# A change to a kernel

A Trainium2 kernel in Tile for eight cores. Each change is traced through the code before it is run; then its result is given, and at the end why.

## The inputs

From the reference program:

~~~python
kernel_name = 'mk_seq_preln_d2_jaxref_r4_a160ed'
~~~

The reference program's inputs, by name, type and shape, before any split over the cores:

~~~text
L0_attn_x: bfloat16 [2, 2048, 256]
L0_attn_Wqkv: bfloat16 [768, 256]
L0_attn_Wproj: bfloat16 [256, 256]
L0_attn_bproj: bfloat16 [256]
L0_ffn_gate_w: bfloat16 [8, 256]
L0_ffn_w1: bfloat16 [8, 256, 256]
L0_ffn_w3: bfloat16 [8, 256, 256]
L0_ffn_w2: bfloat16 [8, 256, 256]
L1_attn_Wq: bfloat16 [256, 256]
L1_attn_Wk: bfloat16 [256, 256]
L1_attn_Wv: bfloat16 [256, 256]
L1_attn_Wo: bfloat16 [256, 256]
L1_ffn_centroid: bfloat16 [8, 256]
L1_ffn_Wg: bfloat16 [8, 256, 684]
L1_ffn_bg: bfloat16 [8, 684]
L1_ffn_W1: bfloat16 [8, 256, 684]
L1_ffn_b1: bfloat16 [8, 684]
L1_ffn_W2: bfloat16 [8, 684, 256]
L1_ffn_b2: bfloat16 [8, 256]
~~~

## The kernel

This version passes the check below. Parts that the changes do not touch are left out, as marked.

~~~python
import math
import ml_dtypes
import numpy as np
from concourse import mybir
BF = mybir.dt.bfloat16
F32 = mybir.dt.float32
U32 = mybir.dt.uint32
AF = mybir.ActivationFunctionType
OP = mybir.AluOpType
AX = mybir.AxisListType
ALL = [list(range(8))]
CORES = ("core_a", "core_b", "hbm")
def input_shard_spec():
    return {
        "L0_attn_x": (None, CORES, None),
        "L0_ffn_w1": (CORES, None, None),
        "L0_ffn_w3": (CORES, None, None),
        "L0_ffn_w2": (CORES, None, None),
        "L1_attn_Wq": (CORES, None),
        "L1_attn_Wk": (CORES, None),
        "L1_attn_Wv": (CORES, None),
        "L1_attn_Wo": (CORES, None),
    }
def _consts():
    r = np.arange(128)
    ident = np.eye(128)
    same = (r[:, None] // 16) == (r[None, :] // 16)
# ... lines 28 to 34 left out
    iota = np.tile(np.arange(8.0)[None, :], (128, 1))
# ... lines 36 to 40 left out
def kernel(tc, ins, outs):
    nc = tc.nc
    V, S, G, T, Y = nc.vector, nc.scalar, nc.gpsimd, nc.tensor, nc.sync
# ... lines 44 to 46 left out
    cf_d = nc.inline_tensor(cf_np, name="cf_table")
    from contextlib import ExitStack
    with ExitStack() as es:
        cp = es.enter_context(tc.sbuf_pool(name="const", bufs=1))
# ... lines 51 to 55 left out
        ET = mybir.EngineType
        es.enter_context(tc.manual_schedule(engines={ET.PE, ET.Activation, ET.DVE, ET.Pool}))
        rot = [0]
        def pm(shape, dt, name):
            rot[0] = (rot[0] + 1) % 3
            return px(shape, dt, name) if rot[0] == 2 else pg(shape, dt, name)
        def pg(shape, dt, name):
            return pp.tile(shape, dt, name=name, tag="gu", bufs=2)
        def px(shape, dt, name):
            return pp.tile(shape, dt, name=name, tag="x", bufs=1)
        def psc(shape, dt, name):
            return pp.tile(shape, dt, name=name, tag="sc", bufs=2)
        xin = l0.tile([128, 4, 256], BF, name="xin")
        Y.dma_start(out=xin[:], in_=ins["L0_attn_x"].rearrange("b (i p) d -> p (b i) d", p=128))
        cb = cp.tile([128, 264], BF, name="cb")
        S.dma_start(out=cb[:], in_=cb_d[:, :])
        rows = l0.tile([1, 256], BF, name="rows")
        S.dma_start(out=rows[:], in_=ins["L0_attn_bproj"][:].rearrange("(o d) -> o d", o=1))
        wl = l0.tile([128, 3, 2, 256], BF, name="wl")
        wqkv = l0.tile([128, 6, 256], BF, name="wqkv", tag="wqkv")
        cf = cp.tile([128, cf_np.shape[1]], F32, name="cf")
# ... lines 77 to 81 left out
        wa = l0.tile([128, 256], BF, name="wa")
        for m, nm in enumerate(("Wq", "Wk", "Wv", "Wo")):
            Y.dma_start(out=wa[32 * m:32 * m + 32, :], in_=ins["L1_attn_" + nm][:, :])
        wpr = l0.tile([128, 2, 256], BF, name="wpr")
        Y.dma_start(out=wpr[:], in_=ins["L0_attn_Wproj"].rearrange("(c p) d -> p c d", p=128))
        gc = cp.tile([16, 256], BF, name="gc")
        Y.dma_start(out=gc[0:8, :], in_=ins["L0_ffn_gate_w"][:, :])
        Y.dma_start(out=gc[8:16, :], in_=ins["L1_ffn_centroid"][:, :])
        brow = cp.tile([128, 128], BF, name="brow")
# ... lines 91 to 94 left out
        b2r = cp.tile([8, 256], BF, name="b2r")
# ... lines 96 to 106 left out
        onesb = cp.tile([1, 128], BF, name="onesb")
        V.memset(onesb[:], 1.0)
        vext = l0.tile([128, 4, 2, 129], BF, name="vext")
        V.memset(vext[:, :, :, 128:129], 1.0)
        vmes, kmes, kall, vall = [], [], [], []
        for b in range(2):
            vmes.append(cp.tile([128, 2, 16, 17], BF, name=f"vme{b}"))
            kmes.append([cp.tile([128, 256], BF, name=f"kme0{g}") for g in range(2)] if b == 0 else [cp.tile([128, 512], BF, name="kme1")])
            kall.append([cp.tile([128, 8, 256], BF, name=f"ka0{g}") for g in range(2)] if b == 0 else [cp.tile([128, 8, 512], BF, name="ka1")])
            vall.append(cp.tile([128, 8, 544], BF, name=f"va{b}"))
            V.memset(vmes[b][:, :, :, 16:17], 1.0)
        def keys(b, g):
            return kall[0][g][:] if b == 0 else kall[1][0][:].rearrange("p r (g t) -> p r g t", g=2)[:, :, g]
        wg = cp.tile([128, 2, 43 * 128], BF, name="wg")
        wu = cp.tile([128, 2, 43 * 128], BF, name="wu")
        def load_gu():
            for c in range(2):
                for w, nm in ((wg, "L1_ffn_Wg"), (wu, "L1_ffn_W1")):
                    for h in range(2):
                        Y.dma_start(out=w[:, c, h * 2736:(h + 1) * 2736].rearrange("p (e h) -> p e h", e=4),
                                    in_=ins[nm][4 * h:4 * h + 4, c * 128:(c + 1) * 128, :].rearrange("e p h -> p e h"))
        span = [(684 * e // 128, (684 * e + 683) // 128) for e in range(8)]
        need = [b // 4 for _, b in span]
        last_q = (43 - 1) // 4
        x1 = cp.tile([128, 4, 256], F32, name="x1")
        x2 = cp.tile([128, 4, 256], F32, name="x2")
        neglead, lead1 = cf[:, 181:182], cf[:, 182:183]
        EPS = 1e-6
        def ln(src, n, tag):
            st = sp.tile([128, n, 6], F32, name="st", tag="st" + tag)
            mv = sp.tile([128, n, 2], F32, name="mv", tag="mv" + tag)
            for t in range(n):
                V.bn_stats(st[:, t], src(t))
            for t in range(n):
                V.bn_aggr(mv[:, t], st[:, t])
            rs = sp.tile([128, n], F32, name="rs", tag="rs" + tag)
            ve = sp.tile([128, n], F32, name="ve", tag="ve" + tag)
            V.tensor_scalar(ve[:], mv[:, :, 1], 1e-5, None, op0=OP.add)
            G.tensor_tensor(rs[:], ve[:], eneg[:, :n], op=OP.pow)
            return mv, rs
        def pw(src, n, tag):
            o = sp.tile([128, n], F32, name="pw", tag="pw" + tag)
            G.tensor_tensor(o[:], src, epos[:, :n], op=OP.pow)
            return o
        def top2(lg, tag):
            m8 = sp.tile([128, 8], F32, name="m8", tag="m8" + tag)
            i8 = sp.tile([128, 8], U32, name="i8", tag="i8" + tag)
            f8 = sp.tile([128, 2], F32, name="f8", tag="f8" + tag)
            V.max(m8[:], lg)
            V.max_index(i8[:], m8[:], lg)
            V.tensor_copy(f8[:], i8[:, 0:2])
            return m8, f8
        def weights(dst, f8, th, half):
            w01 = sp.tile([128, 2], F32, name="w01", tag="w01")
            V.tensor_scalar(w01[:, 0:1], th[:], 0.5 * half, 0.5 * half, op0=OP.mult, op1=OP.add)
            V.tensor_scalar(w01[:, 1:2], th[:], -0.5 * half, 0.5 * half, op0=OP.mult, op1=OP.add)
            t1 = sp.tile([128, 8], F32, name="t1", tag="t1")
            t2 = sp.tile([128, 8], F32, name="t2", tag="t2")
            V.tensor_scalar(t1[:], iota8, f8[:, 0:1], w01[:, 0:1], op0=OP.is_equal, op1=OP.mult)
            V.tensor_scalar(t2[:], iota8, f8[:, 1:2], w01[:, 1:2], op0=OP.is_equal, op1=OP.mult)
            V.tensor_add(dst, t1[:], t2[:])
        def bcast(dst, src):
            with tc.collective(replica_groups=ALL, shared_outs=[dst[:]], sems=1) as cc:
                (r0,) = cc.sems
                n = cc.remote_dma_broadcast_einops(dst[:], src, remote_sem=r0, repeat="R p f -> S p R f")
                cc.wait_inc(r0, n, acquire=[dst[:]])
        wqkvT = l0.tile([128, 2, 768], BF, name="wqkvT")
        xnTs = [l0.tile([128, 2, 256], BF, name=f"xnT{b}") for b in range(2)]
        wmA = l0.tile([128, 1024], BF, name="wmA")
        wmB = l0.tile([128, 768], BF, name="wmB")
        wallA = cp.tile([128, 8, 1024], BF, name="wallA", tag="wallA")
        wallB = cp.tile([128, 8, 768], BF, name="wallB", tag="wallB")
        mv, rs = ln(lambda t: xin[:, t], 4, "a")
        tpw = pm([128, 2, 2, 2, 128], BF, "tpw")
        for k in range(2):
# ... lines 182 to 186 left out
        xn = l0.tile([128, 4, 256], BF, name="xn")
# ... lines 188 to 206 left out
        phk = l0.tile([128, 4, 256], BF, name="phk")
        kvss = [l0.tile([128, 2, 17], F32, name=f"kvs{b}") for b in range(2)]
        kvas = [l0.tile([128, 8, 34], F32, name=f"kva{b}") for b in range(2)]
# ... lines 210 to 218 left out
        def q_mm(b):
            qp = (psc if b else pm)([128, 2, 256], F32, "qp")
            qps.append(qp)
            for g in range(2):
                for c in range(2):
                    T.matmul(qp[:, g], wqkvT[:, c, g * 128:(g + 1) * 128], xnTs[b][:, c], start=(c == 0), stop=(c == 1))
        def key_exp(b):
            ek = l0.tile([128, 2, 256], BF, name="ek", bufs=2)
            S.activation(ek[:], kvps[b][:, :, 0:256], AF.Exp)
            S.copy(vext[:, 2 * b:2 * b + 2, :, 0:128], kvps[b][:, :, 256:512].rearrange("p i (g m) -> p i g m", g=2))
            return ek
        def key_min(ek):
            V.tensor_scalar(ek[:], ek[:], 1.0, None, op0=OP.min)
        def key_phi(b, ek):
            V.scalar_tensor_tensor(phk[:, 2 * b:2 * b + 2], kvps[b][:, :, 0:256], 0.0, ek[:], op0=OP.max, op1=OP.add)
        def sums_mm(b):
            kp = pm([128, 2, 129], F32, "kp")
            for g in range(2):
                for i in range(2):
                    T.matmul(kp[:, g], phk[:, 2 * b + i, g * 128:(g + 1) * 128], vext[:, 2 * b + i, g], start=(i == 0), stop=(i == 1))
            return kp
        def sums(b, kp):
            km = l0.tile([128, 2, 8, 16], BF, name="km", bufs=2)
            V.tensor_mul(km[:], kp[:, :, 0:128].rearrange("p g (h m) -> p g h m", h=8), mask8.unsqueeze(1).unsqueeze(3).to_broadcast([128, 2, 8, 16]))
            V.tensor_reduce(kvss[b][:, :, 0:16], km[:].rearrange("p g h m -> p g m h"), axis=AX.X, op=OP.add)
            V.tensor_copy(kvss[b][:, :, 16:17], kp[:, :, 128:129])
            bcast(kvas[b], kvss[b][:].rearrange("p a b -> p (a b)"))
        def q_exp(b):
            eq = l0.tile([128, 2, 256], BF, name="eq", tag=f"eq{b}")
            S.activation(eq[:], qps[b][:], AF.Exp)
            return eq
        def q_phi(b, eq):
            qT = l0.tile([128, 2, 256], BF, name=f"qT{b}")
            qTs.append(qT)
            V.tensor_scalar(eq[:], eq[:], 1.0, None, op0=OP.min)
            V.scalar_tensor_tensor(qT[:], qps[b][:], 0.0, eq[:], op0=OP.max, op1=OP.add)
        def kv_recv(b):
            kvr = l0.tile([128, 2, 17], F32, name="kvr", bufs=2)
            V.tensor_reduce(kvr[:].rearrange("p a b -> p (a b)"), kvas[b][:].rearrange("p r f -> p f r"), axis=AX.X, op=OP.add)
            kvbd = l0.tile([128, 2, 8, 17], BF, name="kvbd", bufs=2)
            V.tensor_mul(kvbd[:], kvr[:].unsqueeze(2).to_broadcast([128, 2, 8, 17]),
                         mask8.unsqueeze(1).unsqueeze(3).to_broadcast([128, 2, 8, 17]))
            kvbds.append(kvbd)
# ... lines 262 to 274 left out
        bb = pm([128, 256], F32, "bb")
        T.matmul(bb[:], onesb[0:1, 0:128], rows[0:1, :], start=True, stop=True)
        bbs = l0.tile([128, 256], BF, name="bbs")
        S.copy(bbs[:], bb[:])
# ... lines 279 to 290 left out
        wprT = l0.tile([128, 2, 256], BF, name="wprT")
# ... lines 292 to 296 left out
        gcT = cp.tile([128, 2, 16], BF, name="gcT")
# ... lines 298 to 301 left out
        def out0(b):
            ops = psc([128, 2, 512], F32, "ops")
            for i in range(2):
                for g in range(2):
                    t = 2 * b + i
                    T.matmul(ops[:, i, g * 136:(g + 1) * 136], qTs[b][:, g, i * 128:(i + 1) * 128], kvbds[b][:, g].rearrange("p h m -> p (h m)"), start=(g == 0), stop=(g == 1), skip_group_check=True)
            yield
            o17 = ops[:, :, 0:272].rearrange("p i (h m) -> p i h m", m=17)
            den = sp.tile([128, 2, 16], F32, name="den")
            V.tensor_scalar(den[:], o17[:, :, :, 16], 1e-6, None, op0=OP.add)
            V.reciprocal(den[:], den[:])
            oa = l0.tile([128, 2, 16, 16], BF, name="oa", bufs=2)
# ... lines 314 to 320 left out
            oT = l0.tile([128, 2, 2, 128], BF, name="oT", bufs=2)
# ... lines 322 to 329 left out
        we0 = cp.tile([128, 4, 8], F32, name="we0")
        x2Ts = {"late": False}
        def moe0_head(b):
            mv, rs = ln(lambda t: x1[:, 2 * b + t], 2, "b")
            yield
            xms = []
            for i in range(2):
                xm = wp.tile([128, 256], BF, name="xm", bufs=2)
# ... lines 338 to 340 left out
            x2T = wp.tile([128, 2, 256], BF, name="x2T", bufs=2)
# ... lines 342 to 348 left out
        def moe0_route(b):
# ... lines 350 to 356 left out
            m8 = sp.tile([128, 2, 8], F32, name="rm8")
            i8 = sp.tile([128, 2, 8], U32, name="ri8")
            f8 = sp.tile([128, 2, 2], F32, name="rf8")
            dif = sp.tile([128, 2], F32, name="rdif")
# ... lines 361 to 367 left out
            th = sp.tile([128, 2], F32, name="rth")
            S.activation(th[:], dif[:], AF.Tanh, scale=0.5)
            yield
            w = sp.tile([128, 2, 2], F32, name="rw")
            V.tensor_scalar(w[:, 0], th[:], 0.5 * half, 0.5 * half, op0=OP.mult, op1=OP.add)
            V.tensor_scalar(w[:, 1], th[:], -0.5 * half, 0.5 * half, op0=OP.mult, op1=OP.add)
            tk = sp.tile([128, 2, 2, 8], F32, name="rtk")
# ... lines 375 to 379 left out
        def moe0_gu(b, e, defer=False):
# ... lines 381 to 386 left out
            sg = l0.tile([128, 2, 256], BF, name="sg", bufs=2)
            S.activation(sg[:], gu[:, 0], AF.Silu)
            def product():
                hh = wp.tile([128, 2, 256], BF, name="hh", bufs=3)
                V.tensor_mul(hh[:], sg[:], gu[:, 1])
                return hh
            return product if defer else product()
        def moe0_dn(b, e, hh, alloc):
            dp = alloc([128, 2, 256], F32, "dp")
            for i in range(2):
                for f in range(2):
                    T.matmul(dp[:, i], hh[:, f, i * 128:(i + 1) * 128], wallB[:, e, f * 256:(f + 1) * 256], start=(f == 0), stop=(f == 1))
            if alloc is not px and (b == 1 or e < 6):
                ys = l0.tile([128, 2, 256], BF, name="ys", bufs=2)
# ... lines 401 to 407 left out
        EARLY = 3
        lk = {"x": None, "g": None}
        def moe0_late(b):
            x2T = x2Ts[b]
            def dn(e, hh):
                lk["x"] = "A"
                dp = px([128, 2, 256], F32, "dp")
                for i in range(2):
                    for f in range(2):
                        T.matmul(dp[:, i], hh[:, f, i * 128:(i + 1) * 128], wallB[:, e, f * 256:(f + 1) * 256], start=(f == 0), stop=(f == 1))
                    yield 262
                lk["x"] = None
                for i in range(2):
                    t = 2 * b + i
                    V.scalar_tensor_tensor(x1[:, t], dp[:, i], we0[:, t, e:e + 1], x1[:, t], op0=OP.mult, op1=OP.add)
            prev = None
            for e in range(EARLY, 8):
                gu = []
                lk["g"] = "A"
                for k in range(2):
                    gp = pg([128, 2, 256], F32, "g0")
                    for f in range(2):
                        for c in range(2):
                            T.matmul(gp[:, f], wallA[:, e, k * 512 + c * 256 + f * 128:k * 512 + c * 256 + f * 128 + 128], x2T[:, c], start=(c == 0), stop=(c == 1))
                        if f == 0:
                            if k == 1:
                                th = wp.tile([128, 2, 256], BF, name="th0", bufs=2)
# ... lines 435 to 437 left out
                    if k == 1:
                        ga = wp.tile([128, 2, 256], BF, name="ga0", bufs=2)
                        V.scalar_tensor_tensor(ga[:], th[:], 1.0, gu[0][:], op0=OP.add, op1=OP.mult)
                        hh = wp.tile([128, 2, 256], BF, name="hh", bufs=3)
                        V.scalar_tensor_tensor(hh[:], ga[:], 0.5, gu[1][:], op0=OP.mult, op1=OP.mult)
                        lk["g"] = None
                    yield 262
                if prev is not None:
                    yield from dn(e - 1, prev)
                prev = hh
            yield
            yield
            yield from dn(7, prev)
            x2Ts["late"] = True
            yield
        waT = cp.tile([128, 2, 4, 256], BF, name="waT")
        qpad = cp.tile([128, 2, 2, 4, 256], BF, name="qpad")
        qss = []
        qwait = [False]
        def prep(b):
            st = sp.tile([128, 2, 6], F32, name="pst")
            mv = sp.tile([128, 2, 2], F32, name="pmv")
            for i in range(2):
                V.bn_stats(st[:, i], x1[:, 2 * b + i])
            for i in range(2):
                V.bn_aggr(mv[:, i], st[:, i])
            rs = sp.tile([128, 2], F32, name="prs")
            V.tensor_scalar(rs[:], mv[:, :, 1], 1e-5, None, op0=OP.add)
# ... lines 466 to 468 left out
            spt = wp.tile([128, 2, 256], F32, name="spt", bufs=1)
            ss = sp.tile([128, 2], F32, name="ss")
            sqj = wp.tile([128, 256], BF, name="sqj", bufs=1)
            for i in range(2):
                V.tensor_scalar(spt[:, i], x1[:, 2 * b + i], mv[:, i, 0:1], rs[:, i:i + 1], op0=OP.subtract, op1=OP.mult)
                V.tensor_scalar(spt[:, i], spt[:, i], -8.0, 8.0, op0=OP.max, op1=OP.min)
                if b == 0:
                    S.activation(sqj[:, 1:256], spt[:, i, 1:256], AF.Square, accum_out=ss[:, i:i + 1])
                else:
                    V.scalar_tensor_tensor(sqj[:, 1:256], spt[:, i, 1:256], 1.0, spt[:, i, 1:256], op0=OP.mult, op1=OP.mult, accum_out=ss[:, i:i + 1])
            yield
            rt3 = sp.tile([128, 3, 2], F32, name="rt3")
# ... lines 481 to 488 left out
            z = sp.tile([128, 2], F32, name="z")
            w_ = sp.tile([128, 2], F32, name="w_")
            V.tensor_scalar(z[:], rt3[:, 0], 1.0 + EPS, None, op0=OP.max)
            V.tensor_add(w_[:], z[:], rt3[:, 1])
            lnw = sp.tile([128, 2], F32, name="lnw")
            d0 = sp.tile([128, 2], F32, name="d0")
            dn = sp.tile([128, 2], F32, name="dn")
# ... lines 496 to 502 left out
            fv = sp.tile([128, 2], F32, name="fv")
            V.scalar_tensor_tensor(fv[:], lnw[:], 0.001, dn[:], op0=OP.max, op1=OP.mult)
            vb = wp.tile([128, 2, 256], BF, name="vb")
# ... lines 506 to 509 left out
            vT = wp.tile([128, 2, 256], BF, name="vT")
# ... lines 511 to 516 left out
            def projmm(which):
                pr = pm([128, 2, 256], F32, "pr")
                for g in range(2):
                    for c in range(2):
                        T.matmul(pr[:, g], waT[:, c, which, g * 128:(g + 1) * 128], vT[:, c], start=(c == 0), stop=(c == 1))
                return pr
            def proj(which, pr=None):
                cl = wp.tile([128, 2, 256], BF, name="cl", bufs=2)
                pr = pr or projmm(which)
                V.tensor_scalar(cl[:], pr[:], lo5, hi5, op0=OP.max, op1=OP.min)
                sq = wp.tile([128, 2, 256], BF, name="sq", bufs=2)
                V.tensor_mul(sq[:], cl[:], cl[:])
                return cl, sq
            def vproj():
                vp = pm([128, 2, 256], F32, "vp")
                for i in range(2):
                    for c in range(2):
                        T.matmul(vp[:, i], vT[:, c, i * 128:(i + 1) * 128], waT[:, c, 2], start=(c == 0), stop=(c == 1))
                return vp
            def vfin(vp, cpy):
                cpy(vmes[b][:, :, :, 0:16], vp[:].rearrange("p i (h m) -> p i h m", h=16))
                bcast(vall[b], vmes[b][:].rearrange("p a b c -> p (a b c)"))
            qs = wp.tile([128, 2, 256], BF, name="qs", bufs=2)
            qss.append(qs)
            if b == 0:
                def mm(dst, which, g):
                    for c in range(2):
                        T.matmul(dst, waT[:, c, which, g * 128:(g + 1) * 128], vT[:, c], start=(c == 0), stop=(c == 1))
                def clip(pr, shape, tags):
                    cl = wp.tile(shape, BF, name="clh", tag=tags[0], bufs=2)
                    V.tensor_scalar(cl[:], pr[:], lo5, hi5, op0=OP.max, op1=OP.min)
                    sq = wp.tile(shape, BF, name="sqh", tag=tags[1], bufs=2)
                    return cl, sq
                def lead(sq, shape, alloc, tag):
                    sm = alloc(shape, F32, "sm")
                    T.matmul(sm[:], bsum, sq[:], start=True, stop=True)
                    x0 = wp.tile(shape, BF, name="x0h", tag=tag, bufs=2)
                    S.activation(x0[:], sm[:], AF.Sqrt, bias=xb1)
                    return x0
                def kfin(g, x0, cl):
                    V.scalar_tensor_tensor(kmes[0][g][:], x0, neglead, cl, op0=OP.mult, op1=OP.add)
                    bcast(kall[0][g], kmes[0][g][:])
                def qfin(g, x0, cl):
                    V.scalar_tensor_tensor(qs[:, g], x0, lead1, cl, op0=OP.mult, op1=OP.add)
                    for p_ in range(4):
                        V.tensor_scalar(qpad[:, 0, g, p_], qs[:, g], par[p_], None, op0=OP.mult)
# ... lines 563 to 584 left out
            xe = wp.tile([128, 2, 2, 8, 16], BF, name="xe", bufs=1)
            V.memset(xe[:], 0.0)
            def roots(sq, sign):
                lk["x"] = "A"
                sm = px([128, 2, 2, 8], F32, "smt")
                for i in range(2):
                    for g in range(2):
                        T.matmul(sm[:, i, g], sq[:, g, i * 128:(i + 1) * 128], hsum, start=True, stop=True)
                yield
                sr = sp.tile([128, 32], F32, name="sr")
# ... lines 595 to 620 left out
            yield
            yield from roots(sqk, -1.0)
            V.tensor_add(kmes[1][0][:].rearrange("p (a b) -> p a b", a=2), roots_out[0][:], clk[:])
            bcast(kall[1][0], kmes[1][0][:])
            qwait[0] = True
            yield
            qwait[0] = False
            yield from roots(sqq, 1.0)
            V.tensor_add(qs[:], roots_out[1][:], clq[:])
            yield
# ... lines 631 to 633 left out
        def drain(it):
            for _ in it:
                pass
        def chain(*its):
            for it in its:
                yield from it
        bcol = cp.tile([128, 2, 43], BF, name="bcol")
        bcolf = cp.tile([128, 2, 43], F32, name="bcolf")
        csqb = cp.tile([128, 8], F32, name="csqb")
        def late_consts():
# ... lines 644 to 652 left out
            csq = sp.tile([16, 1], F32, name="csq")
            cj = wp.tile([16, 256], BF, name="cj")
            V.scalar_tensor_tensor(cj[:], gc[:], 1.0, gc[:], op0=OP.mult, op1=OP.mult, accum_out=csq[:])
            cdg = sp.tile([16, 16], F32, name="cdg")
# ... lines 657 to 659 left out
            cq_p = pm([128, 16], F32, "cq_p")
            T.matmul(cq_p[:], onesf[0:16, :], cdg[:], start=True, stop=True)
            yield
            V.tensor_copy(csqb[:], cq_p[:, 8:16])
            lk["x"] = lk["g"] = None
            yield
        def idle(n):
            for _ in range(n):
                yield
        def wat_copies():
            wat = wallB[:, :, 512:768].rearrange("p r (c m e) -> p c m r e", c=2, m=4)
            for c in range(2):
                for m in range(4):
                    G.tensor_copy(waT[:, c, m].rearrange("p (r e) -> p r e", r=8), wat[:, c, m])
                yield
# ... lines 675 to 697 left out
        for k, _ in enumerate(p0):
# ... lines 699 to 703 left out
            if k in (0, 1, 2):
                f_.append(moe0_gu(1, k, True))
            if k in (2, 3, 6):
                h_.append(f_[len(h_)]())
            if k in (8, 9):
                for e in ((0, 1) if k == 8 else (2,)):
                    moe0_dn(1, e, h_[e], psc if e == 2 else pm)
        e0.close()
        wqs = ExitStack()
        wq = wqs.enter_context(tc.sbuf_pool(name="work1", bufs=2, reuse_waits="tile"))
        wds = {}
        def load_wd():
            for h, es_ in enumerate(((0, 1, 3, 4), (2, 5, 6, 7))):
                n = sum(span[e][1] - span[e][0] + 1 for e in es_)
                wd = cp.tile([128, n, 256], BF, name=f"wd{h}", tag=("wallB", "wallA")[h])
# ... lines 719 to 742 left out
        def gate_gu():
            V.memset(wg[:, :, 5472:5504], 0.0)
            V.memset(wu[:, :, 5472:5504], 0.0)
            for w in (wg, wu):
                for c in range(2):
                    for h in range(2):
                        V.tensor_copy(w[0:1, c, h * 2736:h * 2736 + 1], vall[0][0:1, 0, 0:1])
            load_gu()
        cond = []
        def flag():
            mx = sp.tile([128, 5], F32, name="mx")
            for k, kt in enumerate(kmes[0] + kmes[1]):
                V.tensor_reduce(mx[:, k:k + 1], kt[:], axis=AX.X, op=OP.min)
                yield from idle(1)
            for b in range(2):
                V.tensor_reduce(mx[:, 3 + b:4 + b], qss[b][:].rearrange("p a b -> p (a b)"), axis=AX.X, op=OP.max)
                yield from idle(1)
            m2 = sp.tile([128, 2], F32, name="m2")
            V.tensor_reduce(m2[:, 0:1], mx[:, 0:3], axis=AX.X, op=OP.min)
            V.tensor_reduce(m2[:, 1:2], mx[:, 3:5], axis=AX.X, op=OP.max)
            fl = cp.tile([128, 8, 2], F32, name="fl")
# ... lines 764 to 766 left out
            fm = sp.tile([128, 2], BF, name="fm")
            V.tensor_reduce(fm[:, 0:1], fl[:, :, 0], axis=AX.X, op=OP.min)
            V.tensor_reduce(fm[:, 1:2], fl[:, :, 1], axis=AX.X, op=OP.max)
            yield
# ... lines 771 to 774 left out
            f2_ = sp.tile([1, 2], F32, name="f2_")
            V.tensor_reduce(f2_[:, 0:1], ft[:, 0], axis=AX.X, op=OP.min)
            V.tensor_reduce(f2_[:, 1:2], ft[:, 1], axis=AX.X, op=OP.max)
            V.tensor_scalar(f2_[:, 0:1], f2_[:, 0:1], -1.0, f2_[:, 1:2], op0=OP.mult, op1=OP.mult)
            V.tensor_scalar(f2_[:, 0:1], f2_[:, 0:1], 80.0, None, op0=OP.is_gt)
            bad = cp.tile([1, 1], mybir.dt.int32, name="bad")
# ... lines 781 to 787 left out
        def emit_scores(s):
            blk, g, r, c = steps[s]
            b, i = blk // 2, blk % 2
            kk = keys(b, g)
            sc = psc([128, 2, 4, 128], F32, "scr")
            for j in range(2):
                T.matmul(sc[:, j], kk[64 * j:64 * j + 64, r, c * 128:(c + 1) * 128],
                         qpad[64 * j:64 * j + 64, b, g, :, i * 128:(i + 1) * 128], start=True, stop=True)
            scs[s] = sc
        def emit_exp(s):
            pt = wq.tile([128, 2, 4, 128], BF, name="pt", bufs=3 + 2)
            S.activation(pt[:].rearrange("p a b c -> p (a b c)"), scs.pop(s)[:].rearrange("p a b c -> p (a b c)"), AF.Exp, scale=0.25)
            pts[s] = pt
        def emit_av(s):
            blk, g, r, c = steps[s]
            first = s % 32 == 0
            last = s % 32 == 31
            if first:
                avs[blk] = pp.tile([128, 16, 17], F32, name="av", tag="av", bufs=1)
            av = avs[blk]
            vv = vall[blk // 2][:].rearrange("p r (c h m) -> p r c h m", c=2, h=16)
            pt = pts.pop(s)
            for j in range(2):
                for p_ in range(4):
                    h = 8 * g + 4 * j + p_
                    T.matmul(av[:, h], pt[:, j, p_], vv[:, r, c, h], start=first, stop=(r == 7 and c == 1), skip_group_check=True)
                    first = False
            if last:
                rec = sp.tile([128, 16], F32, name="rec")
                V.reciprocal(rec[:], av[:, :, 16])
                o_sb = wq.tile([128, 16, 16], BF, name="o_sb")
                V.tensor_mul(o_sb[:], av[:, :, 0:16], rec[:].unsqueeze(2).to_broadcast([128, 16, 16]))
                osb[blk] = o_sb
        info = {}
        def pro(t, gap=1, last=False):
            o_sb = osb[t]
            of = o_sb[:].rearrange("p h m -> p (h m)")
            tp = px([128, 2, 128], BF, "tpo2")
            lk["x"] = "P"
            for c in range(2):
                T.transpose(tp[:, c], of[:, c * 128:(c + 1) * 128], ident)
            oT = wq.tile([128, 2, 128], BF, name="oT2", bufs=1)
            V.tensor_copy(oT[:], tp[:])
            yield
            o2 = px([128, 256], F32, "o2")
            lk["x"] = "P"
            for c in range(2):
                T.matmul(o2[:], oT[:, c], waT[:, c, 3], start=(c == 0), stop=(c == 1))
            o2s = wq.tile([128, 256], F32, name="o2s", bufs=1)
            V.tensor_copy(o2s[:], o2[:])
            junk = wq.tile([128, 256], F32, name="junk", bufs=1)
            n2 = sp.tile([128, 1], F32, name="n2")
            V.scalar_tensor_tensor(junk[:, 1:256], o2s[:, 1:256], 1.0, o2s[:, 1:256], op0=OP.mult, op1=OP.mult, accum_out=n2[:])
            V.tensor_scalar(n2[:], n2[:], EPS, 25.0, op0=OP.add, op1=OP.min)
            vn = pw(n2[:], 1, "vn")
            ex = sp.tile([128, 1], F32, name="ex")
            G.tensor_tensor(ex[:], ee[:, 0:1], vn[:], op=OP.pow)
            yield
            yield from idle(gap)
            ri = sp.tile([128, 2], F32, name="ri")
            V.tensor_scalar(ri[:, 1:2], vn[:], 2.0, 2.0 * EPS, op0=OP.mult, op1=OP.add)
            V.reciprocal(ri[:, 1:2], ri[:, 1:2])
            yield
            V.reciprocal(ri[:, 0:1], ex[:])
            sh = sp.tile([128, 1], F32, name="sh")
            V.tensor_scalar(sh[:], ex[:], ri[:, 0:1], ri[:, 1:2], op0=OP.subtract, op1=OP.mult)
            V.tensor_scalar(o2s[:], o2s[:], sh[:], 8.0, op0=OP.mult, op1=OP.min)
            V.tensor_scalar(o2s[:], o2s[:], -8.0, None, op0=OP.max)
            s2 = sp.tile([128, 1], F32, name="s2")
            V.scalar_tensor_tensor(junk[:, 1:256], o2s[:, 1:256], 1.0, o2s[:, 1:256], op0=OP.mult, op1=OP.mult, accum_out=s2[:])
            V.tensor_scalar(s2[:], s2[:], 1.0, EPS, op0=OP.add, op1=OP.add)
            o20 = pw(s2[:], 1, "o20")
            V.tensor_add(x2[:, t, 1:256], o2s[:, 1:256], x1[:, t, 1:256])
            yield
            yield from idle(gap)
            V.tensor_add(x2[:, t, 0:1], o20[:], x1[:, t, 0:1])
            mv, rs = ln(lambda _: x2[:, t], 1, "d")
            yield
            yield from idle(gap)
            xm = wq.tile([128, 256], BF, name="xm2", bufs=1)
            V.tensor_scalar(xm[:], x2[:, t], mv[:, 0, 0:1], rs[:, 0:1], op0=OP.subtract, op1=OP.mult)
            yield
            yield from idle(gap)
            tp = px([128, 2, 128], BF, "tpm2")
            lk["x"] = "P"
            for c in range(2):
                T.transpose(tp[:, c], xm[:, c * 128:(c + 1) * 128], ident)
            x3T = wq.tile([128, 2, 128], BF, name="x3T")
            V.tensor_copy(x3T[:], tp[:])
            x3h = x3T
            if not last:
                x3h = wq.tile([128, 2, 128], BF, name="x3h")
                V.tensor_scalar(x3h[:], tp[:], 0.5, None, op0=OP.mult)
            xf = wq.tile([128, 256], F32, name="xf2", bufs=1)
            V.tensor_scalar(xf[:], x2[:, t], mv[:, 0, 0:1], rs[:, 0:1], op0=OP.subtract, op1=OP.mult)
            xsq = sp.tile([128, 1], F32, name="xsq")
            V.scalar_tensor_tensor(junk[:], xf[:], 1.0, xf[:], op0=OP.mult, op1=OP.mult, accum_out=xsq[:])
            we = sp.tile([128, 8], F32, name="we1")
            info[t] = (x3h, x3T, we, 1.0 if last else 2.0)
            yield
            lp = px([128, 8], F32, "lp2")
            lk["x"] = "P"
            for c in range(2):
                T.matmul(lp[:], x3T[:, c], gcT[:, c, 8:16], start=(c == 0), stop=(c == 1))
            d2 = sp.tile([128, 8], F32, name="d2")
            V.scalar_tensor_tensor(d2[:], lp[:], -2.0, csqb[:], op0=OP.mult, op1=OP.add)
            V.tensor_scalar(d2[:], d2[:], xsq[:], 1e-12, op0=OP.add, op1=OP.max)
            m8, f8 = top2(d2[:], "d")
            ds = pw(m8[:, 0:2], 2, "ds")
            yield
            yield
            dif = sp.tile([128, 1], F32, name="dif2")
            V.tensor_sub(dif[:], ds[:, 0:1], ds[:, 1:2])
            yield
            th = sp.tile([128, 1], F32, name="th")
            S.activation(th[:], dif[:], AF.Tanh, scale=0.5)
            yield
            weights(we[:], f8, th, 1.0)
            web = sp.tile([128, 8], BF, name="web")
            V.tensor_copy(web[:], we[:])
            yield
            wtp = px([8, 128], BF, "wtp")
            lk["x"] = "P"
            T.transpose(wtp[:], web[:], ident)
            weT = sp.tile([8, 128], BF, name="weT")
            V.tensor_copy(weT[:], wtp[:])
            yield
            bp = px([128, 256], F32, "bp")
            lk["x"] = "P"
            T.matmul(bp[:], weT[:], b2r[:], start=True, stop=True)
            V.tensor_add(x2[:, t], bp[:], x2[:, t])
            yield
        def chunks(q):
            return range(4 * q, min(4 * q + 4, 43))
        def gmm(dst, w, q, xT, ks=(0, 1, 2, 3)):
            for k, j in enumerate(chunks(q)):
                if k not in ks:
                    continue
                for c in range(2):
                    T.matmul(dst[:, k], w[:, c, 128 * j:128 * j + 128], xT[:, c], start=(c == 0), stop=(c == 1))
        def pav(shape, dt, name):
            return pp.tile(shape, dt, name=name, tag="av", bufs=1)
        def down_mm(e, st, alloc):
            return [dp for _, dp in down_part(e, st, alloc)][-1]
        def down_part(e, st, alloc):
            dp = alloc([128, 256], F32, "dp1")
            wd, base = wds[e]
            j0, j1 = span[e]
            for j in range(j0, j1 + 1):
                T.matmul(dp[:], st[j // 4][:, j % 4], wd[:, base + j - j0], start=(j == j0), stop=(j == j1))
                if j == j0 + 2:
                    yield 393, dp
            yield 131 * (j1 - j0 - 2), dp
        def down_add(t, e, dp):
            we = info[t][2]
            if e == 7:
                yms[t] = wq.tile([128, 256], BF, name="ym")
            V.scalar_tensor_tensor(yms[t][:] if e == 7 else x2[:, t], dp[:], we[:, e:e + 1], x2[:, t], op0=OP.mult, op1=OP.add)
        yms = {}
        def store(t):
            ym = yms[t]
            ya = wq.tile([128, 8, 256], BF, name="ya", bufs=1)
            bcast(ya, ym[:])
            ob = out[t // 2].rearrange("(r i p) d -> i p r d", r=8, i=2)
            Y.dma_start(out=ob[t % 2], in_=ya[:])
        f2 = "p a b -> p (a b)"
        use_act = [False]
        def moe1(t):
            x3h, x3T, we, _ = info[t]
            raw, st = {}, {}
            def gate(q, mul):
                gb, th, ub = raw.pop(q)
                n = len(chunks(q))
                ga = wq.tile([128, 4, 128], BF, name="ga1")
                V.scalar_tensor_tensor(ga[:, :n].rearrange(f2), th[:, :n].rearrange(f2), 1.0, gb[:, :n].rearrange(f2), op0=OP.add, op1=OP.mult)
                hh = wq.tile([128, 4, 128], BF, name="hh1", bufs=5)
                mul(hh[:, :n], ga[:, :n], ub[:, :n])
                st[q] = hh
            for h in range(2 * last_q + 7):
                q = h // 2
                if q <= last_q:
                    n, j = len(chunks(q)), 4 * q
                if h % 2 == 0 and q - 1 in raw:
                    th = wq.tile([128, 4, 128], BF, name="th1")
                    m = len(chunks(q - 1))
                    S.activation(th[:, :m], raw[q - 1][0][:, :m], AF.Tanh)
                    raw[q - 1][1] = th
                if h % 2 == 0:
                    if use_act[0] and q <= last_q:
                        yield from moe1_tail(t, q, st, lambda: gate(q - 1, V.tensor_mul))
                        return
                    if q <= last_q:
                        while lk["g"] is not None:
                            yield
                        lk["g"] = "M"
                        gp = pg([128, 4, 128], F32, "gp1")
                        gmm(gp, wg, q, x3h, (0, 1))
                        yield 264
                        gmm(gp, wg, q, x3h, (2, 3))
                        gb = wq.tile([128, 4, 128], BF, name="gb1")
                        lk["g"] = None
                        V.tensor_add(gb[:, :n], gp[:, :n], bcol[:, 0, j:j + n].unsqueeze(2).to_broadcast([128, n, 128]))
                        yield 132 * (n - 2)
                elif q <= last_q:
                    while lk["g"] is not None:
                        yield
                    lk["g"] = "M"
                    up = pg([128, 4, 128], F32, "up1")
                    gmm(up, wu, q, x3T, (0, 1))
                    yield 264
                    gmm(up, wu, q, x3T, (2, 3))
                    ub = wq.tile([128, 4, 128], BF, name="ub1")
                    lk["g"] = None
                    V.tensor_add(ub[:, :n], up[:, :n], bcol[:, 1, j:j + n].unsqueeze(2).to_broadcast([128, n, 128]))
                    raw[q] = [gb, None, ub]
                    yield 132 * (n - 2)
                if h % 2 and 1 <= q <= last_q + 1:
                    gate(q - 1, G.tensor_mul)
                if q > last_q:
                    yield 270
                for e in range(8):
                    if 2 * need[e] + 6 == h:
                        while lk["x"] is not None:
                            yield
                        lk["x"] = "M"
                        for c, dp in down_part(e, st, px):
                            yield c
                        down_add(t, e, dp)
                        lk["x"] = None
            yield
            store(t)
            yield
        rot3 = [0]
        swap = [False]
        entered = [False]
        full = [0]
        held, adds = [], []
        def flush(keep=0):
            while adds:
                down_add(*adds.pop(0))
            while len(held) > keep:
                st, p_, u_, sgs, tag = held.pop(0)
                if not isinstance(sgs, list):
                    n = len(chunks(p_))
                    hh = wq.tile([128, 4, 128], BF, name="hh4", tag=tag[0], bufs=tag[1])
                    V.tensor_mul(hh[:, :n], sgs[:, :n], u_[:, :n])
                    st[p_] = hh
                    continue
                hh = wq.tile([128, 4, 128], BF, name="hh2", bufs=6)
                for k, j in enumerate(chunks(p_)):
                    V.scalar_tensor_tensor(hh[:, k], u_[:, k], bcolf[:, 1, j:j + 1], sgs[k][:], op0=OP.add, op1=OP.mult)
                st[p_] = hh
        def moe1_tail(t, q0=0, st=None, before=None):
            x3h, x3T, we, gs = info[t]
            entered[0] = True
            st = {} if st is None else st
            rest_of = q0 > 0
            todo = [e for e in range(8) if 2 * need[e] + 6 >= 2 * q0]
            for q in range(q0, last_q + (4 if rest_of else 3)):
                nxt = None
                if q == q0 + 1 and before:
                    before()
                if q <= last_q:
                    rot3[0] += 1
                    if rot3[0] % 3 == 0:
                        g_, u_ = pg([128, 4, 128], F32, "gt1")[:], pg([128, 4, 128], F32, "ut1")[:]
                    else:
                        gu = psc([128, 2, 4, 128], F32, "gu1")
                        g_, u_ = gu[:, 0], gu[:, 1]
                    gmm(g_, wg, q, x3h)
                    gmm(u_, wu, q, x3T)
                    flush(1)
                    if (rest_of and not full[0] & 2) or (not rest_of and q % 2):
                        sg = wq.tile([128, 4, 128], BF, name="sg4", tag="th1")
                        ub = wq.tile([128, 4, 128], BF, name="ub4", tag="ub1")
                        for k, j in enumerate(chunks(q)):
                            S.activation(sg[:, k], g_[:, k], AF.Silu, bias=bcolf[:, 0, j:j + 1], scale=gs)
                        for k, j in enumerate(chunks(q)):
                            S.activation(ub[:, k], u_[:, k], AF.Identity, bias=bcolf[:, 1, j:j + 1])
                        nxt = (st, q, ub, sg, ("hh1", 5) if rest_of else ("hh2", 6))
                    sgs = []
                    for k, j in enumerate(chunks(q) if nxt is None else ()):
                        sg = wq.tile([128, 128], BF, name="sg1", tag=("th1", "gb1", "ub1", "ga1")[k])
                        S.activation(sg[:], g_[:, k], AF.Silu, bias=bcolf[:, 0, j:j + 1], scale=gs)
                        sgs.append(sg)
                    nxt = nxt or (st, q, u_, sgs, None)
                flush(0 if nxt is None or not rest_of else 1)
                if nxt:
                    held.append(nxt)
                while not full[0] & 1 and todo and need[todo[0]] + (3 if rest_of else 2) <= q:
                    while len(adds) > (1 if full[0] & 4 else 0):
                        down_add(*adds.pop(0))
                    e = todo.pop(0)
                    swap[0] = not swap[0]
                    adds.append((t, e, down_mm(e, st, px if swap[0] and full[0] & 4 else pav)))
                yield
            flush()
            store(t)
            yield
        N = len(steps)
        sideA = chain(moe0_late(1), prep(1), flag())
        sideB = chain(load_wd(), late_consts())
        pros, moes = [], []
        ended = set()
        def step_(key, it):
            try:
                return next(it)
            except StopIteration:
                ended.add(key)
        def free(me, banks="xg"):
            return all(lk[k] in (None, me) for k in banks)
        def advance(key, it, credit, must=""):
            while credit > 0 or any(lk[k] == key for k in must):
                c = step_(key, it)
                if c is None:
                    break
                credit -= c
            return credit
        def all_moes():
            for t in range(3):
                while t not in info:
                    yield
                yield
                yield from moe1(t)
        rest = all_moes()
        ca = cm = 0
        emit_scores(0)
        for s in range(N):
            if s + 1 < N:
                emit_scores(s + 1)
            emit_exp(s)
            if lk["x"] == "P":
                lk["x"] = None
            if s == 4:
                gate_gu()
            if s >= 2 and not (qwait[0] and s < 48):
                if free("A"):
                    ca = advance("A", sideA, min(ca, 0) + 650)
            if s >= 20 and x2Ts["late"] and free("B"):
                step_("B", sideB)
            if s >= 32 and s % 32 == 3 + 1:
                t = s // 32 - 1
                pros.append((t, pro(t)))
            for t, p in pros:
                if t not in ended and free("P", "x"):
                    step_(t, p)
            busy = any(t not in ended for t, _ in pros)
            cm = advance("M", rest, min(cm, 0) + (500 if s < 80 else 620), "xg")
            if s >= 3:
                emit_av(s - 3)
        for s in range(N - 3, N):
            emit_av(s)
        use_act[0] = True
        lk["x"] = None
        full[0] = 1
        while not entered[0]:
            next(rest)
        p = pro(3, 0, True)
        next(p)
        npro = 1
        full[0] = 0
        while 3 not in info:
            next(p)
            npro += 1
            if npro <= 5:
                full[0] = 3 if npro == 5 else 0
                next(rest, None)
        full[0] = 2
        next(p)
        pace = [3, 1, 1, 0, 1]
        for q, _ in enumerate(moe1_tail(3)):
            if q < 5:
                next(rest, None)
            for _ in range(pace[q] if q < 5 else 1):
                if step_(3, p) is None and 3 in ended:
                    full[0] |= 4
            next(rest, None)
        drain(p)
        drain(rest)
        drain(sideA)
        wqs.close()
        def exact(t):
            b, i = t // 2, t % 2
            mx = wq.tile([128, 16, 4], F32, name="mxs")
            mq = wq.tile([128, 16], BF, name="mq")
            for h in range(16):
                g, j, p_ = h // 8, h % 8 // 4, h % 4
                for u in range(4):
                    sm = psc([128, 2, 256], F32, "smx")
                    T.matmul(sm[:], qpad[64 * j:64 * j + 64, b, g, p_, i * 128:(i + 1) * 128], keys(b, g)[64 * j:64 * j + 64, 2 * u:2 * u + 2, :], start=True, stop=True)
                    V.tensor_reduce(mx[:, h, u:u + 1], sm[:].rearrange("p a b -> p (a b)"), axis=AX.X, op=OP.max)
            V.tensor_reduce(mq[:], mx[:], axis=AX.X, op=OP.max)
            tp = px([16, 128], BF, "tpmq")
            T.transpose(tp[:], mq[:], ident)
            nm = wq.tile([16, 16, 128], BF, name="nm")
            V.tensor_mul(nm[:], tp[:].unsqueeze(1).to_broadcast([16, 16, 128]), id16.unsqueeze(2).to_broadcast([16, 16, 128]))
            mb = wq.tile([128, 16, 128], BF, name="mb")
            for u in range(4):
                mp = pg([128, 4, 128], F32, "mp")
                T.matmul(mp[:], on16[:], nm[:, 4 * u:4 * u + 4], start=True, stop=True)
                V.tensor_copy(mb[:, 4 * u:4 * u + 4], mp[:])
            for s in range(32 * t, 32 * t + 32):
                emit_scores(s)
                sc, g = scs[s], steps[s][1]
                V.tensor_sub(sc[:].rearrange("p j q t -> p (j q) t"), sc[:].rearrange("p j q t -> p (j q) t"), mb[:, 8 * g:8 * g + 8])
                emit_exp(s)
                emit_av(s)
            drain(pro(t, 1, True))
            drain(moe1_tail(t))
        with tc.If(cond[0] != 0):
            with tc.sbuf_pool(name="work2", bufs=1) as wq:
                on16 = wq.tile([16, 128], BF, name="on16")
                V.memset(on16[:], 1.0)
                info.clear()
                for t in range(4):
                    exact(t)
~~~

## The check

Each version is built for the chip and then run in the instruction-level simulator with its race detector on. The run must end, and the outputs must be finite and agree with the reference within bounds. A version can fail by a data race, a semaphore race, a deadlock, NaN or inf, wrong values, a read of memory that it has not written, or a refusal by the build. The simulator fills memory that was never written with NaN and refuses most reads of bytes that still belong to an earlier tile. Tile gives a tile its slot at its first write; tiles of one tag take their slots in the order in which the code first writes them, while other ready work may be reordered; a deadlock over slots is found when the kernel is built. The race detector takes semaphore waits and drains, with what follows from them, as order. Queue order serves between TensorE's matmuls and transposes, except in the row-tile case below; on another engine it does not order a compute instruction's write after an earlier compute instruction's read, whatever the distance. It also counts as data races, when nothing orders them, two engines on one PSUM bank and 32-partition quadrant, reads included; two matmuls from different row tiles of one tiling mode into one bank and quadrant; and two Pool instructions in which different Q7 cores both read or both write the same 16 partitions, the cores being counted from each operand's start partition. A wait on an engine's compute instruction covers its earlier compute instructions. Most reads of SBUF or PSUM bytes last written under another tensor's name are refused, padding included.

## Change 1, to the kernel above

~~~diff
--- before.py
+++ after.py
@@ -974,7 +974,7 @@
                     raw[q - 1][1] = th
                 if h % 2 == 0:
                     if use_act[0] and q <= last_q:
-                        yield from moe1_tail(t, q, st, lambda: gate(q - 1, V.tensor_mul))
+                        yield from moe1_tail(t, q, st, lambda: [gate(k, V.tensor_mul) for k in list(raw)], True)
                         return
                     if q <= last_q:
                         while lk["g"] is not None:
@@ -1003,8 +1003,6 @@
                     yield 132 * (n - 2)
                 if h % 2 and 1 <= q <= last_q + 1:
                     gate(q - 1, G.tensor_mul)
-                if q > last_q:
-                    yield 270
                 for e in range(8):
                     if 2 * need[e] + 6 == h:
                         while lk["x"] is not None:
@@ -1014,7 +1012,7 @@
                             yield c
                         down_add(t, e, dp)
                         lk["x"] = None
-            yield
+                yield
             store(t)
             yield
         rot3 = [0]
@@ -1037,11 +1035,10 @@
                 for k, j in enumerate(chunks(p_)):
                     V.scalar_tensor_tensor(hh[:, k], u_[:, k], bcolf[:, 1, j:j + 1], sgs[k][:], op0=OP.add, op1=OP.mult)
                 st[p_] = hh
-        def moe1_tail(t, q0=0, st=None, before=None):
+        def moe1_tail(t, q0=0, st=None, before=None, rest_of=False):
             x3h, x3T, we, gs = info[t]
             entered[0] = True
             st = {} if st is None else st
-            rest_of = q0 > 0
             todo = [e for e in range(8) if 2 * need[e] + 6 >= 2 * q0]
             for q in range(q0, last_q + (4 if rest_of else 3)):
                 nxt = None
@@ -1131,8 +1128,8 @@
             for t, p in pros:
                 if t not in ended and free("P", "x"):
                     step_(t, p)
-            busy = any(t not in ended for t, _ in pros)
-            cm = advance("M", rest, min(cm, 0) + (500 if s < 80 else 620), "xg")
+            if s % (8 if s < 64 else 4):
+                advance("M", rest, 1e9)
             if s >= 3:
                 emit_av(s - 3)
         for s in range(N - 3, N):
~~~

### Trace

1. The hunks in order.
 - Tail call in `moe1`: `before` now gates every key in `raw`, and a fifth argument `True` is passed.
 - `if q > last_q: yield 270` is removed.
 - The `yield` after the `for h` loop moves to the end of each trip.
 - `moe1_tail`: `rest_of` becomes a parameter instead of `q0 > 0`.
 - Main loop: `busy` and the credit pacing go; `advance("M", rest, 1e9)` runs when `s % (8 if s < 64 else 4)` is nonzero.
 - No tile is added. The code order around tags gu, sc, x, av, th1, gb1, ub1, ga1, hh1 (5) and hh2 (6) changes.

2. Can `advance` with 1e9 run away or return holding a lock? It stops at the first `None`. `moe1` yields `None` only at the end of each h, in the lock-wait loops, and around `store`. `lk["g"] = "M"` spans only `yield 264`; `lk["x"] = "M"` spans only `down_part`, whose yields are 393 and 131*3 or 131*4. No lock is held at return, so dropping `must="xg"` is harmless.

3. The new `before`: at h = 2q, `raw` holds only q-1, since `gate(q - 1, ...)` at each odd h pops the older one, and its `th` is set just above the tail call. At q = 0 `raw` is empty and the list is empty. Closed.

4. Where is M when the main loop ends? Here last_q = 10 and `need` = 1, 2, 4, 5, 6, 8, 9, 10, so downs fall at h = 8, 10, 14, 16, 18, 22, 24, 26 of 27 trips. `pro(0)` is appended at s = 36 and sets `info[0]` in its 11th step, s = 46. M runs h0 at 47, h7 at 55, h8 at 57 and h14 at 63. h18 at 69 waits for x, held as "P" by `pro(1)`, until 70. h24 at 78 waits until 81, and h26 falls at 83. `store(0)` is at 85 and moe 1 h0 at 87.
 Skipping multiples of 4: h8 at 98, h10 finishes at 102, h16 at 113, h20 at 118, h26 at 126, `store(1)` at 127.
 The `roots` lines are partly left out, so a few steps of delay are possible. Nine steps separate h20 from the end, so a small delay still leaves moe 1 beyond its last even h with q <= 10.

5. Is `we` written before moe 0's first down? `weights` is the 16th step of `pro(0)`, s = 51 if unblocked, and h8 is at 57. `roots` may block a few of those steps; the hidden lines do not settle how many. Left there.

6. x3T has two slots. Tile 2 is written around s = 110; moe 0's last up matmul is at s = 74. Tile 3 comes after moe 1 has ended. Closed.

7. After the loop, `while not entered[0]: next(rest)` reaches moe 2 at h = 0 with `use_act[0]` set: `moe1_tail(2, 0, st, ..., True)`. So q0 = 0 and `rest_of` is True, the case the new parameter serves. All eleven groups of token block 2 now go through the tail. Call its trips R0, R1, ... and those of `moe1_tail(3)` T0, T1, ....
 Order from the driver: R0 (full = 1); R1, R2, R3 (full = 0); R4 (full = 3); then full = 2: T0, R5, R6, T1, R7, R8, T2, R9, R10, T3, R11, R12.

8. Which hh tag does each use? R0 to R3 take the sg4 path, tag hh1. From R4 on, `full[0] & 2` is set, so R4 to R10 take the `sgs` path, and `flush` writes them as `name="hh2", bufs=6`. T trips use hh2 as well: even ones by `sgs`, odd ones by `("hh2", 6)`. Does hh1 overflow? Only R0 to R3 use it, four of five. Closed.

9. The hh2 writes on VectorE, in code order. R trips flush with keep 1; T trips end with `flush(0)`.
 - T0: R3 (hh1), then R4 (hh2, first).
 - R6: T0.
 - T1: R5, then R6.
 - R8: T1.
 - T2: R7, then R8.
 - R10: T2.
 - T3: `flush(1)` writes R9, then `flush(0)` writes R10.

10. The reads that free them. Spans in chunks: e2 10–16, e3 16–21, e4 21–26, e5 26–32, e6 32–37. For R, downs need `need + 3 <= q`: e0 and e1 at R5, e2 at R7, e3 at R8, e4 at R9, e5 at R11. R4 (chunks 16–19) is free after e3. R5 (20–23) is free after e4. R6 (24–27) and R7 (28–31) wait for e5; R8 (32–35) waits for e6. For T, `need + 2 <= q`: e0 at T3 is the first.
 On reaching T3, eight tiles have been written and R4 and R5 freed. Six are live: T0, R6, T1, R7, R8, T2. The tag is full.

11. Does R9's write in T3 hang? It needs a slot. In T3 TensorE issues the gmm into gu (T2's u was read in R10's flush), then T's e0 down, reading T0 and T1, both written. Its `pav` slot is free because e4's `down_add` was emitted in R10. That down frees T0, so R9 gets a slot. This one closes by waiting on TensorE.

12. R10's write follows at once in T3's `flush(0)`. Live now: R9, R6, T1, R7, R8, T2, again six. T1 waits for T's e1, at T4. The next down in TensorE order is R's e5, in R11, which would free R6 and R7. Where does its PSUM come from? `px if swap[0] and full[0] & 4 else pav`: full is 2, since `p` has taken only 13 steps of about 15 by T2 and pace[3] = 0, so `|= 4` has not happened. So e5 needs tag av, `bufs=1`, held by T's e0 result. Its reader is `down_add(3, 0, dp)`, emitted by the `while adds` in R11's flush, on VectorE, after the R10 hh2 write.

13. The cycle: VectorE at hh2(R10) waits for R6 or R7 to be freed. Those wait for TensorE's e5. e5 waits for the av slot. The av slot waits for the `down_add` queued on VectorE behind hh2(R10). `tc.manual_schedule` lists both PE and DVE, so neither order can be changed to break it, and the Trainium skill gives VectorE a strict FIFO. T's e1 is behind e5 on TensorE and cannot help.

14. Would a somewhat later M escape? If moe 1 stopped anywhere in h21 to h26, `next(rest)` finishes it and still enters moe 2 at q0 = 0. Only about nine lost steps would change the entry, and step 4 found nothing of that size in the printed lines.

15. Weighing: the lock, `raw` and x3T suspicions close; the `we` question of step 5 is at most possible. The hh2/av cycle follows from printed order and slot counts. It would be found when slots are assigned at build, before any simulation. The forecast is a deadlock over slots.

Verdict before the run: it deadlocks (chance of passing: 12 in 100).

### Result

The version deadlocked.

~~~text
concourse.bass_interp.DeadlockException: Deadlock detected!
Tile dp1_4490 (needed by I-4491, InstMatmult from kernel.py::937) is waiting for a slot of tag 'av' of pool 'ps' (bufs=1); all of that tag's slots are held by dp1_4480.
Tile hh2_4476 (needed by I-4477, InstTensorScalarPtr from kernel.py::1036) is waiting for a slot of tag 'hh2' (without tag= or offset=, a tile's tag is its name) of pool 'work1' (bufs=6); all of that tag's slots are held by hh2_4262, hh2_4364, hh2_4377, hh2_4432, hh2_4461, hh4_4328.
If the tiles on a line above must be live at the same time, raise bufs= for their tag or give some of them another tag.
Core 0, ins I-4478, InstTensorScalarPtr from kernel.py::1036 deadlocked waiting for instruction I-4477, InstTensorScalarPtr from kernel.py::1036 to start in instruction I-4478
Core 0, ins I-4479, InstTensorScalarPtr from kernel.py::1036 deadlocked waiting for instruction I-4478, InstTensorScalarPtr from kernel.py::1036 to start in instruction I-4479
Core 0, ins I-4487, InstTensorScalarPtr from kernel.py::945 deadlocked waiting for instruction I-4479, InstTensorScalarPtr from kernel.py::1036 to start in instruction I-4487
Core 0, ins I-4489, InstTensorTensor from kernel.py::1031 deadlocked waiting for instruction I-4487, InstTensorScalarPtr from kernel.py::945 to start in instruction I-4489
Core 0, ins I-4489, InstTensorTensor from kernel.py::1031 deadlocked waiting for instruction I-4477, InstTensorScalarPtr from kernel.py::1036 to start in instruction I-4489
Core 0, ins I-4492, InstMatmult from kernel.py::937 deadlocked waiting for instruction I-4491, InstMatmult from kernel.py::937 to start in instruction I-4492
Core 0, ins I-4493, InstMatmult from kernel.py::937 deadlocked waiting for instruction I-4492, InstMatmult from kernel.py::937 to start in instruction I-4493
Core 0, ins I-4495, InstMatmult from kernels/tile_o
~~~

## Trying a fix

Steps 12 and 13 found it: `hh2_4476` is R10's tile, `dp1_4490` is e5 of block 2, and `dp1_4480` is block 3's e0. The six `hh2` holders mix both blocks. A repair can separate them; `hh1` stands unused after R3 and costs no space.

~~~diff
--- before.py
+++ after.py
@@ -1032,5 +1032,5 @@
                     st[p_] = hh
                     continue
-                hh = wq.tile([128, 4, 128], BF, name="hh2", bufs=6)
+                hh = wq.tile([128, 4, 128], BF, name="hh2", tag=tag[0], bufs=tag[1])
                 for k, j in enumerate(chunks(p_)):
                     V.scalar_tensor_tensor(hh[:, k], u_[:, k], bcolf[:, 1, j:j + 1], sgs[k][:], op0=OP.add, op1=OP.mult)
@@ -1068,5 +1068,5 @@
                         S.activation(sg[:], g_[:, k], AF.Silu, bias=bcolf[:, 0, j:j + 1], scale=gs)
                         sgs.append(sg)
-                    nxt = nxt or (st, q, u_, sgs, None)
+                    nxt = nxt or (st, q, u_, sgs, ("hh1", 5) if rest_of else ("hh2", 6))
                 flush(0 if nxt is None or not rest_of else 1)
                 if nxt:
~~~

Block 2 now keeps R0 to R10 in `hh1`. At T1 the live tiles are R2 to R6, and at T3 they are R6 to R10: exactly five each time, with R4 and R5 freed by e3 and e4, already issued. Block 3 alone stays under six in `hh2`. No space is added. The `hh1` count has no slack, and a race or an early read of `we` hidden by the build failure remains the main risk. Chance of passing: 80 in 100.

The patched version passed the check.

The run confirms that keeping block 2's eleven groups in `hh1` removes the slot deadlock, and that five slots suffice; the patched version was not run on a chip. The check also reports no race and no early read of `we`, the risk that the forecast named. The patch cures the fault, takes back no part of the change and adds no slot. It gives up block 2's use of free `hh2` slots. Neither hunk was tested alone.

## Why change 1 failed

The deciding rule, from the notes on Tile and the build's message, is that a tile waits at its first write until a slot of its tag is free. With `manual_schedule` holding VectorE and TensorE to code order, a full tag blocks everything queued behind that write, including a read that would release another tag.

Before the change, credit pacing likely left M several groups into block 2 when the main loop ended, so the tail had fewer of block 2's groups to place beside block 3's. That rests on a rough cost count.

On a chip. The build stops while the instructions are being ordered, so no program exists and nothing reaches a chip.

The trace in hindsight. The forecast was right. Steps 12 and 13 decided it. A recount gives the same `need`, spans, trip order, six live tiles and 13 steps of `p`, and those steps hold.

Step 5 rested on left-out `roots` lines. The failing build stopped too early to settle it; the patched version leaves those steps as they were and passed, so the check finds no early read of `we`. Steps 4 and 14 also leaned on those lines, and the printed slots fit the entry at q0 = 0.

To carry over. When a change moves more of one generator's tiles onto a tag shared with an interleaved generator, count the live tiles at each write in emission order, and check whether the read that frees a slot needs another tag whose release is queued behind that write.
